# A change to a kernel

A Trainium2 kernel in Tile for eight cores. Each change is traced through the code before it is run; then its result is given, and at the end why.

## The inputs

From the reference program:

~~~python
kernel_name = 'mk_adj_resnorm_d4_adj_r2_2de0ff'
~~~

The reference program's inputs, by name, type and shape, before any split over the cores:

~~~text
x: bfloat16 [8, 1024, 128]
adj: bfloat16 [1024, 1024]
L0_gnn_W: bfloat16 [128, 128]
L0_gnn_b_lin: bfloat16 [128]
L0_gnn_b: bfloat16 [128]
L1_gnn_W1: bfloat16 [128, 256]
L1_gnn_W2: bfloat16 [256, 512]
L1_gnn_W3: bfloat16 [512, 128]
L2_gnn_W1: bfloat16 [256, 128]
L2_gnn_b1: bfloat16 [256]
L2_gnn_g1: bfloat16 [256]
L2_gnn_be1: bfloat16 [256]
L2_gnn_W2: bfloat16 [128, 256]
L2_gnn_b2: bfloat16 [128]
L2_gnn_g2: bfloat16 [128]
L2_gnn_be2: bfloat16 [128]
L3_gnn_W: bfloat16 [128, 384]
~~~

## The kernel

This version passes the check below. Parts that the changes do not touch are left out, as marked.

~~~python
import numpy as np
import concourse.bass as bass
import concourse.tile as tile
from concourse import mybir
BF = mybir.dt.bfloat16
F = mybir.dt.float32
U32 = mybir.dt.uint32
AF = mybir.ActivationFunctionType
ALU = mybir.AluOpType
AX = mybir.AxisListType
ET = mybir.EngineType
EPS = 1e-5
GROUPS = [list(range(8))]
SAFE = 24414.0 / 2
SHIFT = 25.0
LO, HI = 4.0e-36, 2.0e37
def input_shard_spec():
    return {"x": (("core_a", "core_b", "hbm"), None, None)}
def kernel(tc, ins, outs):
    with tc.manual_schedule(engines={ET.PE, ET.Activation, ET.DVE, ET.Pool, ET.SP}):
        body(tc, ins, outs)
def body(tc, ins, outs):
    nc = tc.nc
    out = outs[0]
    PE, ACT, DVE, POOL = nc.tensor, nc.scalar, nc.vector, nc.gpsimd
    PSUM = bass.MemoryType.PSUM
    pid = POOL.partition_id()
    def mm(o, l, r, start, stop, skip=False):
        return PE.matmul(o, l, r, start=start, stop=stop, skip_group_check=skip)
    def sl(c, w=512):
        return slice(c * w, c * w + w)
    with tc.tile_pool(name="cst", bufs=1) as cst:
        sbg = tc.tile_pool(name="sb0", bufs=1, side="right")
        sb = sbg.__enter__()
        ACT.preload_act_table_set("natural_log_exp_and_others")
        ident = cst.tile([128, 128], BF, name="ident")
        DVE.memset(ident[:], 1.0)
        POOL.affine_select(out=ident[:], in_=ident[:], compare_op=ALU.is_equal, fill=0.0, base=0,
                           pattern=[[-1, 128]], channel_multiplier=1)
        onesf = cst.tile([128, 1], F, name="onesf")
        DVE.memset(onesf[:], 1.0)
        minus = cst.tile([128, 1], F, name="minus")
        DVE.memset(minus[:], -1.0)
        lbias = cst.tile([128, 1], F, name="lbias")
        DVE.memset(lbias[:], -SHIFT)
        nident = cst.tile([128, 128], BF, name="nident")
        POOL.tensor_scalar(nident[:], ident[:], -2.0 ** 60, 0.0, ALU.mult, ALU.add)
        ones = cst.tile([128, 128], BF, name="ones")
        DVE.memset(ones[:], 1.0)
        epst = cst.tile([128, 1], F, name="epst")
        DVE.memset(epst[:], EPS)
        xn = cst.tile([128, 8, 128], BF, name="xn")
        xv = ins["x"][0].rearrange("(p t) c -> p t c", t=8)
        nc.sync.dma_start(out=xn[:, 0:4, :], in_=xv[:, 0:4, :])
        nc.scalar.dma_start(out=xn[:, 4:8, :], in_=xv[:, 4:8, :])
        W0 = cst.tile([128, 128], BF, name="W0")
        nc.scalar.dma_start(out=W0[:], in_=ins["L0_gnn_W"][:, :])
        def col(name, key, k, eng):
            t = cst.tile([128, k], BF, name=name)
            eng.dma_start(out=t[:], in_=ins[key].rearrange("(k p) -> p k", p=128))
            return t
        Aall = cst.tile([128, 8, 1024], BF, name="Aall")
        A = [Aall[:, t, :] for t in range(8)]
# ... lines 64 to 68 left out
        brow = cst.tile([128, 2, 128], BF, name="brow")
        nc.scalar.dma_start(out=brow[:, 0, :], in_=ins["L0_gnn_b_lin"].rearrange("(o c) -> o c", o=1).broadcast_to([128, 128]))
        nc.scalar.dma_start(out=brow[:, 1, :], in_=ins["L0_gnn_b"].rearrange("(o c) -> o c", o=1).broadcast_to([128, 128]))
        W1 = cst.tile([128, 256], BF, name="W1")
        nc.sync.dma_start(out=W1[:], in_=ins["L1_gnn_W1"][:, :])
        W2 = cst.tile([128, 2, 512], BF, name="W2")
        nc.sync.dma_start(out=W2[:], in_=ins["L1_gnn_W2"].rearrange("(k p) h -> p k h", p=128))
        W3 = cst.tile([128, 4, 128], BF, name="W3")
        nc.sync.dma_start(out=W3[:], in_=ins["L1_gnn_W3"].rearrange("(k p) h -> p k h", p=128))
        B1 = cst.tile([128, 2, 128], BF, name="B1")
        nc.sync.dma_start(out=B1[:], in_=ins["L2_gnn_W1"].rearrange("(k p) h -> p k h", p=128))
        B2 = cst.tile([128, 256], BF, name="B2")
        nc.sync.dma_start(out=B2[:], in_=ins["L2_gnn_W2"][:, :])
        WQ = cst.tile([128, 384], BF, name="WQ")
# ... lines 83 to 87 left out
        ATall = cst.tile([128, 8, 1024], BF, name="ATall")
        AT = [ATall[:, m, :] for m in range(8)]
        x1 = cst.tile([128, 8, 128], BF, name="x1")
        x2 = cst.tile([128, 8, 128], BF, name="x2")
        xs = cst.tile([128, 8, 128], BF, name="xs")
        x3 = cst.tile([128, 8, 128], BF, name="x3")
        qT = cst.tile([128, 1024], BF, name="qT")
        kT = cst.tile([128, 1024], BF, name="kT")
        va = cst.tile([128, 8, 4, 33], BF, name="va")
        DVE.memset(va[:, :, :, 32:33], 1.0)
        ha = cst.tile([128, 8, 129], BF, name="ha")
        DVE.memset(ha[:, :, 128:129], 1.0)
        def w8():
            return sb.tile([128, 1024], BF, name="w8", bufs=16)
        def gather(dst, src, name):
            with tc.collective(replica_groups=GROUPS, shared_outs=[dst], sems=1, stream=name) as cc:
                (recv,) = cc.sems
                cc.remote_dma_broadcast_einops(dst, src, remote_sem=recv, repeat="R p f -> S p R f")
                cc.wait_inc(recv, 16, acquire=[dst])
        class LN:
            def __init__(self, T):
                self.T = T
                self.st = sb.tile([128, T, 6], F, name="ln_st", bufs=3)
                self.mv = sb.tile([128, T, 2], F, name="ln_mv", bufs=6)
                self.rs = sb.tile([128, T], F, name="ln_rs", bufs=3)
                self.nm = None
            def stats(self, t, z):
                DVE.bn_stats(self.st[:, t, :], z)
            def aggr(self):
                for t in range(self.T):
                    DVE.bn_aggr(self.mv[:, t, :], self.st[:, t, :])
            def rstd(self, aggr=True):
                if aggr:
                    self.aggr()
                ACT.activation(self.rs[:], self.mv[:, :, 1], AF.Ln, bias=epst[:])
                ACT.activation(self.rs[:], self.rs[:], AF.Exp, scale=-0.5)
            def act_bias(self):
                self.nm = sb.tile([128, self.T], F, name="ln_nm", bufs=3)
                DVE.scalar_tensor_tensor(self.nm[:], self.mv[:, :, 0], -1.0, self.rs[:], ALU.mult, ALU.mult)
            def apply(self, t, z, res, eng):
                if eng is ACT:
                    ACT.activation(res, z, AF.Identity, bias=self.nm[:, t:t + 1], scale=self.rs[:, t:t + 1])
                else:
                    eng.tensor_scalar(res, z, self.mv[:, t, 0:1], self.rs[:, t:t + 1], ALU.subtract, ALU.mult)
        with tc.tile_pool(name="ps", bufs=1, space=PSUM) as ps:
            count = [0]
            def bk(i, shape=(512,), dt=F):
                count[0] += 1
                return ps.tile([128, *shape], dt, name=f"bk{count[0]}", offset=2048 * i)
            def pair(i):
                return [bk(i)[:], bk(i + 1)[:]]
            def warm(n, i):
                p = bk(i, (128,))
                for _ in range(n):
                    mm(p[:], ones[:], ones[:], True, True)
            warm(19, 7)
            xT = sb.tile([128, 8, 128], BF, name="xT")
            hT = sb.tile([128, 8, 128], BF, name="hT")
            hTn = hT[:].rearrange("d t p -> d p t")
            pb = [bk(c, (1024,), BF) for c in range(2)]
            for c in range(2):
                for j in range(4):
                    PE.transpose(pb[c][:, sl(j, 128)], xn[:, 4 * c + j, :], ident[:])
            xTf = xT[:].rearrange("c t p -> c (t p)")
            DVE.tensor_scalar(xTf[:, sl(0)].bitcast(U32), pb[0][:, sl(0)].bitcast(U32), 0, None, ALU.bitwise_or)
            ACT.copy(xTf[:, sl(1)], pb[1][:, sl(0)])
            hTf = hT[:].rearrange("c t p -> c (t p)")
            for c in range(2):
                p = bk(2 + c)
                mm(p[:], W0[:], xTf[:, sl(c)], True, True)
                if c == 0:
                    DVE.tensor_scalar(hTf[:, sl(c)], p[:], blin[:], None, ALU.add)
                else:
                    ACT.activation(hTf[:, sl(c)], p[:], AF.Identity, bias=blin[:])
            for c in range(2):
                p = bk(c)
                for j in range(4):
                    t = 4 * c + j
                    mm(p[:, sl(j, 128)], xT[:, t, :], W0[:], True, True)
                ACT.copy(ha[:, 4 * c:4 * c + 4, 0:128], p[:].rearrange("p (t c) -> p t c", c=128))
            bsum = sb.tile([128, 128], F, name="bsum")
            xb = sb.tile([128, 8, 128], F, name="xb")
            w0 = sb.tile([128, 8, 128], F, name="w0")
            z0 = sb.tile([128, 8, 128], F, name="z")
            Mk = sb.tile([128, 8, 1024], BF, name="Mk")
            hsq = sb.tile([128, 8, 128], F, name="hsq")
            dtmp = sb.tile([128, 8, 128], BF, name="dtmp")
            dA = sb.tile([128, 8], F, name="dA")
            fl = sb.tile([128, 8], F, name="fl")
            loff = sb.tile([128, 8], F, name="loff")
            lsum = sb.tile([128, 8], F, name="lsum")
            rin = sb.tile([128, 8], F, name="rin")
            s1 = sb.tile([128, 8], F, name="s1")
            s2 = sb.tile([128, 8], F, name="s2")
            for c in range(2):
                POOL.tensor_tensor(hsq[:, 4 * c:4 * c + 4, :], hT[:, 4 * c:4 * c + 4, :], hT[:, 4 * c:4 * c + 4, :], ALU.mult)
            def turn_adj(t, eng):
                p = bk(4 + t % 2, (8, 128), BF)
                for m in range(8):
                    PE.transpose(p[:, m, :], A[t][:, m::8], ident[:])
                d = ATall[:, :, sl(t, 128)]
                if eng is ACT:
                    ACT.copy(d, p[:])
                else:
                    DVE.tensor_scalar(d.bitcast(U32), p[:].bitcast(U32), 0, None, ALU.bitwise_or)
            def l0_limit(t, eng):
                eng.tensor_scalar(Mk[:, :, sl(t, 128)], ATall[:, :, sl(t, 128)], 2.0 ** 127, 0.0, ALU.mult, ALU.add)
            def l0_diag(ts):
                for t in ts:
                    POOL.tensor_tensor(dtmp[:, t, :], A[t][:, t::8], ident[:], ALU.mult)
            def l0_self(c):
                cs = slice(4 * c, 4 * c + 4)
                p = bk(7 if c == 0 else 4, (2, 4))
                for j in range(4):
                    mm(p[:, 0, j:j + 1], hsq[:, 4 * c + j, :], onesf[:], True, True)
                for j in range(4):
                    mm(p[:, 1, j:j + 1], dtmp[:, 4 * c + j, :], ones[:, 0:1], True, True)
                DVE.tensor_copy(dA[:, cs], p[:, 1, :])
                DVE.scalar_tensor_tensor(fl[:, cs], p[:, 0, :], -SHIFT, dA[:, cs], ALU.add, ALU.mult)
                ACT.activation(fl[:, cs], fl[:, cs], AF.Exp, scale=-1.0)
            units0 = [(0, 4, 2, m) for m in range(0, 8, 2)] + [(4, 2, 4, m) for m in (0, 4)] + [(6, 2, 4, m) for m in (0, 4)]
            E0, P0, O0 = {}, {}, {}
            def l0_first(n):
                t0, nt, mp, m0 = units0[n]
                w = 128 * nt
                S = bk(2 * (n % 2), (mp, w))
                for i in range(mp):
                    m = m0 + i
                    mine = t0 <= m < t0 + nt
                    bank = 512 // w
                    mm(S[:, i, :], hT[:, m, :], hTf[:, 128 * t0:128 * t0 + w], i % bank == 0, not mine, skip=True)
                    if mine:
                        mm(S[:, i, sl(m - t0, 128)], nident[:], ident[:], False, True, skip=True)
                E0[n] = w8()[:].rearrange("p (i w) -> p i w", i=mp)
                ACT.activation(E0[n], S[:], AF.Exp, bias=lbias[:])
            def l0_mask(n):
                t0, nt, mp, m0 = units0[n]
                w = 128 * nt
                P0[n] = w8()[:].rearrange("p (i w) -> p i w", i=mp)
                DVE.tensor_tensor(P0[n], E0[n], Mk[:, m0:m0 + mp, 128 * t0:128 * t0 + w], ALU.min)
            def l0_second(n):
                t0, nt, mp, m0 = units0[n]
                if m0 == 0:
                    O0[t0] = bk(6, (770,)) if t0 == 0 else bk(4 if t0 == 4 else 5, (258,))
                o = O0[t0]
                for i in range(mp):
                    for j in range(nt):
                        f = 512 * (j // 2) + 129 * (j % 2)
                        mm(o[:, f:f + 129], P0[n][:, i, sl(j, 128)], ha[:, m0 + i, :], m0 + i == 0 and j % 2 == 0, m0 + i == 7, skip=True)
            lns = [LN(4), LN(2), LN(2)]
            def l0_out(t0):
                l = lns[(0, 0, 1, 2)[t0 // 2]]
                nt = l.T
                cs = slice(t0, t0 + nt)
                o = O0[t0]
                for g in range(nt // 2):
                    DVE.tensor_copy(loff[:, t0 + 2 * g:t0 + 2 * g + 2], o[:, 512 * g + 128:512 * g + 258:129])
                DVE.tensor_tensor(lsum[:, cs], loff[:, cs], fl[:, cs], ALU.mult)
                DVE.tensor_tensor(lsum[:, cs], lsum[:, cs], dA[:, cs], ALU.add)
                DVE.reciprocal(rin[:, cs], lsum[:, cs])
                DVE.tensor_tensor(s2[:, cs], rin[:, cs], dA[:, cs], ALU.mult)
                DVE.tensor_tensor(s1[:, cs], rin[:, cs], fl[:, cs], ALU.mult)
                for j in range(nt):
                    DVE.scalar_tensor_tensor(w0[:, t0 + j, :], ha[:, t0 + j, 0:128], s2[:, t0 + j:t0 + j + 1], xb[:, t0 + j, :], ALU.mult, ALU.add)
                yield
                for j in range(nt):
                    f = 512 * (j // 2) + 129 * (j % 2)
                    DVE.scalar_tensor_tensor(z0[:, t0 + j, :], o[:, f:f + 128], s1[:, t0 + j:t0 + j + 1], w0[:, t0 + j, :], ALU.mult, ALU.add)
                    l.stats(j, z0[:, t0 + j, :])
                    if j == 1:
                        yield
                l.rstd()
                if t0 == 0:
                    for j in range(4):
                        l.apply(j, z0[:, j, :], x1[:, j, :], POOL)
                else:
                    l.act_bias()
                    l.apply(0, z0[:, t0, :], x1[:, t0, :], DVE)
                    l.apply(1, z0[:, t0 + 1, :], x1[:, t0 + 1, :], ACT)
            POOL.tensor_tensor(bsum[:], brow[:, 0, :], brow[:, 1, :], ALU.add)
            l0_diag(range(4))
            turn_adj(0, DVE)
            turn_adj(1, ACT)
            l0_limit(0, DVE)
            turn_adj(2, DVE)
            l0_limit(1, POOL)
            l0_first(0)
            turn_adj(3, DVE)
            l0_limit(2, DVE)
            l0_limit(3, DVE)
            for t in range(4):
                POOL.tensor_tensor(xb[:, t, :], xn[:, t, :], bsum[:], ALU.add)
            l0_diag(range(4, 8))
            l0_first(1)
            l0_self(0)
            l0_mask(0)
            def late(t):
                turn_adj(t, DVE)
                l0_limit(t, POOL)
            steps = {2: [lambda: late(4)], 3: [lambda: late(5)], 4: [lambda: late(6)],
                     5: [lambda: late(7), lambda: l0_self(1), lambda: [
                         POOL.tensor_tensor(xb[:, t, :], xn[:, t, :], bsum[:], ALU.add) for t in range(4, 8)]]}
            todo = []
            for i in range(2, 12):
                if i < 8:
                    l0_first(i)
                for step in steps.get(i, ()):
                    step()
                if i < 9:
                    l0_mask(i - 1)
                if i == 9:
                    p2 = pair(6)
                    for m in range(4):
                        for c in range(2):
                            mm(p2[c], x1[:, m, :], AT[m][:, sl(c)], m == 0, False)
                if 0 <= i - 2 < 8:
                    l0_second(i - 2)
                if todo:
                    if next(todo[0], "end") == "end":
                        todo.pop(0)
                if i - 2 in (3, 5, 7):
                    todo.append(l0_out({3: 0, 5: 4, 7: 6}[i - 2]))
            for g in todo:
                for _ in g:
                    pass
            junk = sb.tile([128, 1024], BF, name="junk")
            dsum = sb.tile([128, 8], F, name="dsum")
            both = [sb.tile([128, 1024], F, name="both", bufs=3) for t in range(8)]
            def degrees(ts, eng):
                for t in ts:
                    if eng is ACT:
                        ACT.activation(junk[:], both[t][:], AF.Identity, accum_out=dsum[:, t:t + 1])
                    else:
                        DVE.reduce_sum(dsum[:, t:t + 1], both[t][:], axis=AX.X)
            B1T = cst.tile([128, 256], BF, name="B1T")
            B2T = cst.tile([128, 2, 128], BF, name="B2T")
            def contract(p, lhs, rhs, m0=0):
                for m in range(m0, 6):
                    for c in range(2):
                        mm(p[c], lhs(m), rhs[m][:, sl(c)], m == 0, False)
                for c in range(2):
                    for m in (6, 7):
                        mm(p[c], lhs(m), rhs[m][:, sl(c)], False, m == 7)
            gT = w8()
            contract(p2, lambda m: x1[:, m, :], AT, 4)
            pw = bk(4, (1024,), BF)
            for k in range(2):
                PE.transpose(pw[:, sl(k, 128)], B1[:, k, :], ident[:])
                PE.transpose(pw[:, sl(2 + k, 128)], B2[:, sl(k, 128)], ident[:])
            bd = sb.tile([128, 2, 128], BF, name="bd")
            POOL.memset(bd[:], 0.0)
            for h in range(4):
                POOL.memset(bd[32 * h:32 * h + 32, :, sl(h, 32)], 1.0)
            pg = bk(5, (2, 128))
            for k in range(2):
                mm(pg[:, k, :], WQ[:, sl(k, 128)], WQ[:, sl(k, 128)], True, True)
            ACT.copy(gT[:, sl(0)], p2[0])
            DVE.tensor_copy(gT[:, sl(1)], p2[1])
            G = sb.tile([128, 2, 128], BF, name="G")
            DVE.tensor_tensor(G[:], pg[:], bd[:], ALU.mult)
            h1 = sb.tile([128, 8, 256], BF, name="h1")
            for k in range(4):
# ... lines 350 to 354 left out
                if k % 2 == 0:
                    ACT.activation(o, pk[:], AF.Relu)
                else:
                    DVE.tensor_scalar(o, pk[:], 0.0, None, ALU.max)
            ACT.copy(B1T[:], pw[:, 0:256])
            ACT.copy(B2T[:], pw[:, 256:512].rearrange("p (k c) -> p k c", c=128))
            g2T = [w8() for k in range(2)]
            pg = bk(5, (2, 128))
            for k in range(2):
                mm(pg[:, k, :], G[:, k, :], G[:, 1 - k, :], True, True)
            GG = sb.tile([128, 2, 128], BF, name="GG")
            ACT.copy(GG[:], pg[:])
            X = sb.tile([128, 128], F, name="X")
            tr = sb.tile([128, 1], F, name="tr")
            trb = sb.tile([128, 3], BF, name="trb")
            pts = sb.tile([128, 3], F, name="pts")
            ok = sb.tile([128, 8], F, name="ok")
            chk = sb.tile([128, 1024], BF, name="chk")
            cnt = sb.tile([128, 1], F, name="cnt")
            cnts = sb.tile([128, 8], F, name="cnts")
            cnt1 = sb.tile([128, 1], F, name="cnt1")
            redoi = sb.tile([128, 1], mybir.dt.int32, name="redoi")
            mine = Aall[:, bass.ds(pid, 1), :].rearrange("p o m -> p (o m)")
            POOL.tensor_scalar(chk[:], mine, 0.0, 1.0, ALU.is_equal, ALU.mult)
            POOL.tensor_tensor(chk[:], chk[:], mine, ALU.add)
            ACT.activation(chk[:], chk[:], AF.Square, bias=minus[:], accum_out=cnt[:])
            gather(cnts[:].rearrange("p (r o) -> p r o", o=1), cnt[:], "chk")
            for t in range(8):
                POOL.tensor_tensor(both[t][:], A[t], AT[t], ALU.add)
            def flags():
                DVE.reduce_sum(cnt1[:], cnts[:], axis=AX.X)
                DVE.tensor_scalar(ok[:], loff[:], HI, None, ALU.is_le)
                DVE.scalar_tensor_tensor(ok[:], lsum[:], LO, ok[:], ALU.is_ge, ALU.mult)
                for l, t in zip(lns, (0, 4, 6)):
                    o = ok[:, t:t + l.T]
                    DVE.scalar_tensor_tensor(o, l.mv[:, :, 1], 1.0e30, o, ALU.is_le, ALU.mult)
                DVE.reduce_sum(bad[:], ok[:], axis=AX.X)
                DVE.tensor_scalar(bad[:], bad[:], -1.0, 8.0, ALU.mult, ALU.add)
                DVE.tensor_tensor(trb[:, 1:2], bad[:], cnt1[:], ALU.add)
                DVE.tensor_copy(trb[:, 2:3], cnt1[:])
            good = sb.tile([128, 1], F, name="good")
            bad = sb.tile([128, 1], F, name="bad")
            badi = sb.tile([128, 1], mybir.dt.int32, name="badi")
            WQs = cst.tile([128, 128], BF, name="WQs")
            for k in range(2):
                pg = pair(6 - 2 * k)
                contract(pg, lambda m: h1[:, m, sl(k, 128)], AT)
                if k == 0:
                    px = bk(0, (2, 128))
                    for i in range(2):
                        mm(px[:, i, :], GG[:, 1 - i, :], GG[:, i, :], True, True)
                    ACT.copy(X[:], px[:, 0, :])
                if k == 1:
                    flags()
                if k == 0:
                    DVE.tensor_tensor(X[:], X[:], px[:, 1, :], ALU.mult)
                    DVE.reduce_sum(tr[:], X[:], axis=AX.X)
                    DVE.tensor_copy(trb[:, 0:1], tr[:])
                else:
                    pt = bk(3, (3,))
                    mm(pt[:], ones[:], trb[:], True, True)
                ACT.copy(g2T[k][:, sl(0)], pg[0])
                DVE.tensor_copy(g2T[k][:, sl(1)], pg[1])
            h2T = [w8() for k in range(4)]
            pq = {}
            def w2(q, k):
                for c in range(2):
                    mm(pq[q][c], W2[:, k, sl(q, 128)], g2T[k][:, sl(c)], k == 0, k == 1)
            def relu2(q):
                ACT.activation(h2T[q][:, sl(0)], pq[q][0], AF.Relu)
                DVE.tensor_scalar(h2T[q][:, sl(1)], pq[q][1], 0.0, None, ALU.max)
            pq[0] = pair(0)
            w2(0, 0)
            DVE.tensor_copy(pts[:], pt[:])
            pq[1] = pair(2)
            w2(1, 0)
            w2(0, 1)
            relu2(0)
            degrees((0, 1), ACT)
            w2(1, 1)
            relu2(1)
            degrees((2, 3), DVE)
            DVE.tensor_scalar(good[:], pts[:, 2:3], 0.0, None, ALU.is_equal)
            DVE.scalar_tensor_tensor(good[:], pts[:, 0:1], SAFE, good[:], ALU.is_lt, ALU.mult)
            DVE.tensor_scalar(redoi[:], pts[:, 1:2], 0.0, None, ALU.not_equal)
            DVE.tensor_scalar(bad[:], good[:], -1.0, 1.0, ALU.mult, ALU.add)
            DVE.tensor_copy(badi[:], bad[:])
            DVE.tensor_scalar(WQs[:], WQ[:, 0:128], good[:], None, ALU.mult)
            DVE.tensor_scalar(bad[:], bad[:], 2.0 ** 100, None, ALU.mult)
            DVE.tensor_scalar(va[:, :, :, 32:33], va[:, :, :, 32:33], bad[:], None, ALU.add)
            pq[2] = pair(4)
            w2(2, 0)
            w2(2, 1)
            relu2(2)
            degrees((4,), DVE)
            degrees((5,), ACT)
            pq[3] = pair(6)
            w2(3, 0)
            w2(3, 1)
            relu2(3)
            degrees((6,), DVE)
            degrees((7,), ACT)
            s3 = sb.tile([128, 8, 128], BF, name="s3")
            for c in range(2):
                p = bk(c)
                for q in range(4):
                    for j in range(4):
                        mm(p[:, sl(j, 128)], h2T[q][:, sl(4 * c + j, 128)], W3[:, q, :], q == 0 and j == 0, q == 3, skip=True)
                (ACT.copy if c == 0 else DVE.tensor_copy)(s3[:, 4 * c:4 * c + 4, :].rearrange("p t c -> p (t c)"), p[:])
            deg = sb.tile([128, 8], F, name="deg")
            DVE.scalar_tensor_tensor(deg[:], dsum[:], 1.0, dA[:], ALU.add, ALU.subtract)
            dinv = cst.tile([128, 8], F, name="dinv")
            ACT.activation(dinv[:], deg[:], AF.Ln)
            ACT.activation(dinv[:], dinv[:], AF.Exp, scale=-0.5)
            dhi = sb.tile([128, 8], BF, name="dhi")
            dlo = sb.tile([128, 8], F, name="dlo")
            DVE.tensor_copy(dhi[:], dinv[:])
            DVE.tensor_tensor(dlo[:], dinv[:], dhi[:], ALU.subtract)
            dd = sb.tile([128, 2, 1024], BF, name="dd")
            for t in range(8):
                POOL.tensor_scalar(dd[:, 0, sl(t, 128)], ident[:], dinv[:, t:t + 1], 0.0, ALU.mult, ALU.add)
                POOL.tensor_scalar(dd[:, 1, sl(t, 128)], ident[:], dlo[:, t:t + 1], 0.0, ALU.mult, ALU.add)
            pz = [bk(2 + i, (256,)) for i in range(4)]
            za = [pz[t // 2][:, sl(t % 2, 128)] for t in range(8)]
            for t in range(8):
                mm(za[t], ident[:], x1[:, t, :], t % 2 == 0, False, skip=True)
            for ts, ms in ((range(4), range(4)), (range(4), range(4, 8)), (range(4, 8), range(8))):
                for t in ts:
                    for m in ms:
                        mm(za[t], AT[m][:, sl(t, 128)], s3[:, m, :], False, m == 7, skip=True)
            rd = sb.tile([128, 8], F, name="rd")
            nmd = sb.tile([128, 8], F, name="nmd")
            ls = [LN(4), LN(4)]
            def l1_norm():
                for c in range(2):
# ... lines 490 to 493 left out
                    l.rstd()
                    DVE.tensor_tensor(rd[:, cs], l.rs[:], dinv[:, cs], ALU.mult)
                    DVE.scalar_tensor_tensor(nmd[:, cs], l.mv[:, :, 0], -1.0, rd[:, cs], ALU.mult, ALU.mult)
                    for j in range(2):
                        t = 4 * c + j
                        DVE.tensor_scalar(xs[:, t, :], za[t], l.mv[:, j, 0:1], rd[:, t:t + 1], ALU.subtract, ALU.mult)
                        t += 2
                        ACT.activation(xs[:, t, :], za[t], AF.Identity, bias=nmd[:, t:t + 1], scale=rd[:, t:t + 1])
            redo_flag = nc.values_load(redoi[0:1, 0:1], min_val=0, max_val=1)
            l1_norm()
            def redo():
                sq = Mk
                DVE.tensor_tensor(sq[:], ATall[:], ATall[:], ALU.mult)
                qt = sb.tile([128, 128], BF, name="redo_q")
                sm = sb.tile([128, 16], F, name="redo_s")
                zt = sb.tile([128, 128], F, name="redo_z")
                ex, ext = [sb.tile([128, 1024], BF, name=f"redo{i}") for i in range(2)]
                big = sb.tile([128, 1024], F, name="T", bufs=2)
                with tc.For_i(0, 8, 1) as t:
                    ACT.copy(qt[:], hT[:, bass.ds(t, 1), :].rearrange("d o p -> d (o p)"))
                    S = bk(0, (1024,))
                    for c in range(2):
                        mm(S[:, sl(c)].rearrange("d (p t) -> d p t", t=8), qt[:], hTn[:, sl(c, 64), :], True, True)
                    DVE.tensor_tensor(big[:], S[:], Aall[:, bass.ds(t, 1), :].rearrange("p o m -> p (o m)"), ALU.mult)
                    DVE.tensor_scalar(junk[:], big[:], 0.0, None, ALU.is_equal)
                    DVE.scalar_tensor_tensor(big[:], junk[:], -1.0e16, big[:], ALU.mult, ALU.add)
                    DVE.reduce_max(sm[:, 0:1], big[:], axis=AX.X)
                    DVE.tensor_scalar(sm[:, 1:2], sm[:, 0:1], -1.0, None, ALU.mult)
                    ACT.activation(ex[:], big[:], AF.Exp, bias=sm[:, 1:2])
                    p = bk(6, (1024,), BF)
                    for m in range(8):
                        PE.transpose(p[:, sl(m, 128)], ex[:, m::8], ident[:])
                    ACT.copy(ext[:], p[:])
                    o = bk(7, (129,))
                    for m in range(8):
                        mm(o[:], ext[:, sl(m, 128)], ha[:, m, :], m == 0, m == 7)
                    DVE.reciprocal(sm[:, 2:3], o[:, 128:129])
                    DVE.scalar_tensor_tensor(zt[:], o[:, 0:128], sm[:, 2:3], xb[:, bass.ds(t, 1), :].rearrange("p o c -> p (o c)"), ALU.mult, ALU.add)
                    DVE.bn_stats(sm[:, 4:10], zt[:])
                    DVE.bn_aggr(sm[:, 10:12], sm[:, 4:10])
                    ACT.activation(sm[:, 12:13], sm[:, 11:12], AF.Ln, bias=epst[:])
                    ACT.activation(sm[:, 12:13], sm[:, 12:13], AF.Exp, scale=-0.5)
                    DVE.tensor_scalar(x1[:, bass.ds(t, 1), :].rearrange("p o c -> p (o c)"), zt[:], sm[:, 10:11], sm[:, 12:13], ALU.subtract, ALU.mult)
                S2 = [sq[:, m, :] for m in range(8)]
                p = pair(6)
                contract(p, lambda m: x1[:, m, :], S2)
                for c in range(2):
                    DVE.tensor_copy(gT[:, sl(c)], p[c])
                for k in range(4):
                    p = bk(k % 2)
                    for j in range(2):
                        mm(p[:, sl(j, 256)], gT[:, sl(2 * k + j, 128)], W1[:], True, True)
                    DVE.tensor_scalar(h1[:, 2 * k:2 * k + 2, :].rearrange("p t c -> p (t c)"), p[:], 0.0, None, ALU.max)
                for k in range(2):
                    p = pair(6 * k)
                    contract(p, lambda m: h1[:, m, sl(k, 128)], S2)
                    for c in range(2):
                        DVE.tensor_copy(g2T[k][:, sl(c)], p[c])
                for q in range(4):
                    p = pair(6 * (q % 2))
                    for c in range(2):
                        for k in range(2):
                            mm(p[c], W2[:, k, sl(q, 128)], g2T[k][:, sl(c)], k == 0, k == 1)
                        DVE.tensor_scalar(h2T[q][:, sl(c)], p[c], 0.0, None, ALU.max)
                for c in range(2):
                    p = bk(c)
                    for q in range(4):
                        for j in range(4):
                            mm(p[:, sl(j, 128)], h2T[q][:, sl(4 * c + j, 128)], W3[:, q, :], q == 0 and j == 0, q == 3, skip=True)
                    DVE.tensor_copy(s3[:, 4 * c:4 * c + 4, :].rearrange("p t c -> p (t c)"), p[:])
                for t in range(8):
                    mm(za[t], ident[:], x1[:, t, :], t % 2 == 0, False, skip=True)
                for t in range(8):
                    for m in range(8):
                        mm(za[t], S2[m][:, sl(t, 128)], s3[:, m, :], False, m == 7, skip=True)
                l1_norm()
            with tc.If(redo_flag == 1):
                redo()
            def x2_apply(c, engines):
                ls[c].act_bias()
                for j, e in enumerate(engines):
                    ls[c].apply(j, za[4 * c + j], x2[:, 4 * c + j, :], e)
            x2_apply(0, (DVE, DVE, ACT, ACT))
            agc = w8()
            af = sb.tile([128, 1024], F, name="T", bufs=2)
            ref = sb.tile([128, 1], F, name="ref")
            nref = sb.tile([128, 1], F, name="nref")
            rhl = sb.tile([128, 2], BF, name="rhl")
            dB = sb.tile([128, 1024], F, name="T", bufs=2)
            p2 = pair(0)
            for m in range(4):
                for c in range(2):
                    mm(p2[c], xs[:, m, :], AT[m][:, sl(c)], m == 0, False, skip=True)
            for h in range(2):
                p = bk(6 + h)
                for s in range(2):
                    mm(p[:], ones[:], dd[:, s, sl(h)], s == 0, s == 1)
                ACT.copy(dB[:, sl(h)], p[:])
            for c in range(2):
                for m in range(4, 8):
                    mm(p2[c], xs[:, m, :], AT[m][:, sl(c)], False, False, skip=True)
                for j in range(4):
                    mm(p2[c][:, sl(j, 128)], xs[:, 4 * c + j, :], ident[:], False, j == 3, skip=True)
# ... lines 597 to 615 left out
            wr = sb.tile([128, 2], F, name="wr")
            def batch_stats(tiles, K, tag, shift=None):
                st = sb.tile([128, K, 3], F, name=f"bst{tag}")
                DVE.memset(st[:, :, 0:1], 1.0)
                raw = sb.tile([128, K, 2, 6], F, name=f"braw{tag}")
# ... lines 621 to 629 left out
                al = sb.tile([128, 8, K * 3], F, name=f"ball{tag}")
                gather(al[:], st[:].rearrange("p k s -> p (k s)"), "bn" + tag)
                mv = sb.tile([128, K, 2], F, name=f"bmv{tag}")
                for k in range(K):
                    DVE.bn_aggr(mv[:, k, :], al[:, :, 3 * k:3 * k + 3])
                rs = sb.tile([128, K], F, name=f"brs{tag}")
# ... lines 636 to 639 left out
            sc = sb.tile([128, 2], F, name="sc")
            tb = sb.tile([128, 2], F, name="tb")
# ... lines 642 to 659 left out
            sc2 = sb.tile([128, 1], F, name="sc2")
            tb2 = sb.tile([128, 1], F, name="tb2")
            flag = nc.values_load(badi[0:1, 0:1], min_val=0, max_val=1)
            nm2 = sb.tile([128, 1], F, name="nm2")
# ... lines 664 to 676 left out
            for j in range(4):
                ls[1].stats(j, za[4 + j])
            def x3_apply(c, j, eng):
                ls[c].apply(j, za[4 * c + j], x3[:, 4 * c + j, :], eng)
            ls[0].act_bias()
# ... lines 682 to 686 left out
            def turn_x3(c, i):
                p = bk(i, (1024,), BF)
                for j in range(4):
                    PE.transpose(p[:, sl(j, 128)], x3[:, 4 * c + j, :], ident[:])
                DVE.tensor_scalar(x3T[:, sl(c)].bitcast(U32), p[:, sl(0)].bitcast(U32), 0, None, ALU.bitwise_or)
            def proj(c, i, w, dst, copy):
                p = bk(i)
                mm(p[:], w[:], x3T[:, sl(c)], True, True)
                copy(dst[:, sl(c)], p[:])
            def proj_v(c, i):
                p = bk(i)
                for j in range(4):
                    t = 4 * c + j
                    mm(p[:, sl(j, 128)], x3T[:, sl(t, 128)], WQ[:, 256:384], True, True)
                DVE.tensor_copy(va[:, 4 * c:4 * c + 4, :, 0:32], p[:].rearrange("p (t h d) -> p t h d", t=4, h=4))
# ... lines 702 to 709 left out
            SCALE = float(1.0 / np.sqrt(32.0))
            ov = out.rearrange("b (p t) c -> p b t c", t=8)
            fin = cst.tile([128, 8, 128], BF, name="fin")
# ... lines 713 to 716 left out
            def first(n):
                t0, nt, mp, hp2, m0 = units[n]
                w = 128 * nt
                cols = slice(128 * t0, 128 * t0 + w)
                S = bk(2 * (n % 3), (2, mp, w))
                for i in range(mp):
                    for h in range(2):
                        r = 32 * (2 * hp2 + h)
                        mm(S[:, h, i, :], kT[r:r + 32, sl(m0 + i, 128)], qT[r:r + 32, cols], True, True)
                E = w8()[:].rearrange("p (h i w) -> p h i w", h=2, i=mp)
                ACT.activation(E, S[:], AF.Exp, scale=SCALE)
                Et[n] = E
            def mask(n):
                t0, nt, mp, hp2, m0 = units[n]
                w = 128 * nt
                cols = slice(128 * t0, 128 * t0 + w)
                E = Et[n]
                P = Pt[n] = w8()[:].rearrange("p (h i w) -> p h i w", h=2, i=mp)
                mk = ATall[:, m0:m0 + mp, cols]
                DVE.tensor_tensor(P, E, mk[:, None].broadcast_to([128, 2, mp, w]), ALU.mult)
            def second(n):
                t0, nt, mp, hp2, m0 = units[n]
                P = Pt[n]
                if m0 == 0:
                    acs[t0, hp2] = bk(6 + hp2, (4, 2, 33))
                    if hp2 == 0:
                        z3s[t0] = sb.tile([128, nt, 128], F, name=f"z3_{t0}")
# ... lines 744 to 750 left out
            def finish(t0, nt, hp2):
# ... lines 752 to 754 left out
                ri = sb.tile([128, 4, 2], F, name="ri", bufs=2)
# ... lines 756 to 774 left out
                ev = cst.tile([128, 8, 128 * nt], BF, name=f"ev{t0}")
# ... lines 776 to 778 left out
            x3r = sb.tile([128, 8, 128], F, name="z")
            POOL.tensor_copy(x3r[:], x3[:])
            def careful():
                def wide(i):
                    return sb.tile([128, 1024], BF, name=("P", "PT")[i % 2], bufs=2)
                xc, qc, kc, vc = wide(0), wide(1), wide(0), wide(1)
                pc, tcm = [sb.tile([128, 1024], BF, name=f"careful{i}") for i in range(2)]
                miss = junk
                qt = sb.tile([128, 128], BF, name="careful_q")
                small = sb.tile([128, 4], F, name="careful_s")
                big = sb.tile([128, 1024], F, name="T", bufs=2)
# ... lines 790 to 804 left out
                with tc.For_i(0, 8, 1) as t:
                    DVE.tensor_scalar(miss[:], Aall[:, bass.ds(t, 1), :].rearrange("p o m -> p (o m)"), 0.0, None, ALU.is_equal)
                    ACT.copy(qt[:], qc[:, bass.ds(t * 128, 128)])
                    for h in range(4):
                        r = slice(32 * h, 32 * h + 32)
                        S = bk(4, (1024,))
# ... lines 811 to 860 left out
~~~

## The check

Each version is built for the chip and then run in the instruction-level simulator with its race detector on. The run must end, and the outputs must be finite and agree with the reference within bounds. A version can fail by a data race, a semaphore race, a deadlock, NaN or inf, wrong values, a read of memory that it has not written, or a refusal by the build. The simulator fills memory that was never written with NaN and refuses most reads of bytes that still belong to an earlier tile. Tile gives a tile its slot at its first write; tiles of one tag take their slots in the order in which the code first writes them, while other ready work may be reordered; a deadlock over slots is found when the kernel is built.

## Change 1, to the kernel above

~~~diff
--- before.py
+++ after.py
@@ -152,19 +152,20 @@
             DVE.tensor_scalar(xTf[:, sl(0)].bitcast(U32), pb[0][:, sl(0)].bitcast(U32), 0, None, ALU.bitwise_or)
             ACT.copy(xTf[:, sl(1)], pb[1][:, sl(0)])
             hTf = hT[:].rearrange("c t p -> c (t p)")
-            for c in range(2):
+            def hx(c):
                 p = bk(2 + c)
                 mm(p[:], W0[:], xTf[:, sl(c)], True, True)
                 if c == 0:
                     DVE.tensor_scalar(hTf[:, sl(c)], p[:], blin[:], None, ALU.add)
                 else:
                     ACT.activation(hTf[:, sl(c)], p[:], AF.Identity, bias=blin[:])
-            for c in range(2):
-                p = bk(c)
-                for j in range(4):
-                    t = 4 * c + j
-                    mm(p[:, sl(j, 128)], xT[:, t, :], W0[:], True, True)
-                ACT.copy(ha[:, 4 * c:4 * c + 4, 0:128], p[:].rearrange("p (t c) -> p t c", c=128))
+            def hnat():
+                for c in range(2):
+                    p = bk(6 + c)
+                    for j in range(4):
+                        t = 4 * c + j
+                        mm(p[:, sl(j, 128)], xT[:, t, :], W0[:], True, True)
+                    ACT.copy(ha[:, 4 * c:4 * c + 4, 0:128], p[:].rearrange("p (t c) -> p t c", c=128))
             bsum = sb.tile([128, 128], F, name="bsum")
             xb = sb.tile([128, 8, 128], F, name="xb")
             w0 = sb.tile([128, 8, 128], F, name="w0")
@@ -179,12 +180,17 @@
             rin = sb.tile([128, 8], F, name="rin")
             s1 = sb.tile([128, 8], F, name="s1")
             s2 = sb.tile([128, 8], F, name="s2")
-            for c in range(2):
+            def l0_square(c):
                 POOL.tensor_tensor(hsq[:, 4 * c:4 * c + 4, :], hT[:, 4 * c:4 * c + 4, :], hT[:, 4 * c:4 * c + 4, :], ALU.mult)
+            turned = {}
             def turn_adj(t, eng):
-                p = bk(4 + t % 2, (8, 128), BF)
+                p = turned[t] = bk(4 + t % 2, (8, 128), BF)
                 for m in range(8):
                     PE.transpose(p[:, m, :], A[t][:, m::8], ident[:])
+                if eng is not None:
+                    evac(t, eng)
+            def evac(t, eng):
+                p = turned[t]
                 d = ATall[:, :, sl(t, 128)]
                 if eng is ACT:
                     ACT.copy(d, p[:])
@@ -202,6 +208,7 @@
                     mm(p[:, 0, j:j + 1], hsq[:, 4 * c + j, :], onesf[:], True, True)
                 for j in range(4):
                     mm(p[:, 1, j:j + 1], dtmp[:, 4 * c + j, :], ones[:, 0:1], True, True)
+                yield
                 DVE.tensor_copy(dA[:, cs], p[:, 1, :])
                 DVE.scalar_tensor_tensor(fl[:, cs], p[:, 0, :], -SHIFT, dA[:, cs], ALU.add, ALU.mult)
                 ACT.activation(fl[:, cs], fl[:, cs], AF.Exp, scale=-1.0)
@@ -247,6 +254,7 @@
                 DVE.reciprocal(rin[:, cs], lsum[:, cs])
                 DVE.tensor_tensor(s2[:, cs], rin[:, cs], dA[:, cs], ALU.mult)
                 DVE.tensor_tensor(s1[:, cs], rin[:, cs], fl[:, cs], ALU.mult)
+                yield
                 for j in range(nt):
                     DVE.scalar_tensor_tensor(w0[:, t0 + j, :], ha[:, t0 + j, 0:128], s2[:, t0 + j:t0 + j + 1], xb[:, t0 + j, :], ALU.mult, ALU.add)
                 yield
@@ -258,37 +266,49 @@
                         yield
                 l.rstd()
                 if t0 == 0:
+                    l.act_bias()
                     for j in range(4):
-                        l.apply(j, z0[:, j, :], x1[:, j, :], POOL)
+                        l.apply(j, z0[:, j, :], x1[:, j, :], (POOL, ACT)[j % 2])
                 else:
                     l.act_bias()
                     l.apply(0, z0[:, t0, :], x1[:, t0, :], DVE)
                     l.apply(1, z0[:, t0 + 1, :], x1[:, t0 + 1, :], ACT)
+            def xbias(ts):
+                for t in ts:
+                    POOL.tensor_tensor(xb[:, t, :], xn[:, t, :], bsum[:], ALU.add)
             POOL.tensor_tensor(bsum[:], brow[:, 0, :], brow[:, 1, :], ALU.add)
-            l0_diag(range(4))
-            turn_adj(0, DVE)
-            turn_adj(1, ACT)
-            l0_limit(0, DVE)
+            selfs = [l0_self(0), l0_self(1)]
+            turn_adj(0, None)
+            l0_diag((0,))
+            hx(0)
+            turn_adj(1, None)
+            hx(1)
+            evac(0, DVE)
+            xbias(range(2))
+            l0_diag((1, 2))
+            l0_first(0)
+            l0_square(0)
+            evac(1, ACT)
+            l0_limit(0, POOL)
             turn_adj(2, DVE)
-            l0_limit(1, POOL)
-            l0_first(0)
+            l0_first(1)
             turn_adj(3, DVE)
             l0_limit(2, DVE)
             l0_limit(3, DVE)
-            for t in range(4):
-                POOL.tensor_tensor(xb[:, t, :], xn[:, t, :], bsum[:], ALU.add)
-            l0_diag(range(4, 8))
-            l0_first(1)
-            l0_self(0)
+            l0_limit(1, POOL)
+            hnat()
+            l0_diag((3,))
+            next(selfs[0])
             l0_mask(0)
-            def late(t):
-                turn_adj(t, DVE)
-                l0_limit(t, POOL)
-            steps = {2: [lambda: late(4)], 3: [lambda: late(5)], 4: [lambda: late(6)],
-                     5: [lambda: late(7), lambda: l0_self(1), lambda: [
-                         POOL.tensor_tensor(xb[:, t, :], xn[:, t, :], bsum[:], ALU.add) for t in range(4, 8)]]}
+            l0_square(1)
+            steps = {2: [lambda: turn_adj(4, ACT), lambda: l0_limit(4, POOL), lambda: next(selfs[0], 0)],
+                     3: [lambda: turn_adj(5, DVE), lambda: l0_limit(5, POOL)],
+                     4: [lambda: turn_adj(6, ACT), lambda: l0_limit(6, POOL), lambda: xbias((2, 3))],
+                     5: [lambda: turn_adj(7, DVE), lambda: l0_limit(7, POOL),
+                         lambda: l0_diag(range(4, 8)), lambda: next(selfs[1]), lambda: xbias(range(4, 8))],
+                     6: [lambda: next(selfs[1], 0)]}
             todo = []
-            for i in range(2, 12):
+            for i in range(2, 11):
                 if i < 8:
                     l0_first(i)
                 for step in steps.get(i, ()):
@@ -300,25 +320,24 @@
                     for m in range(4):
                         for c in range(2):
                             mm(p2[c], x1[:, m, :], AT[m][:, sl(c)], m == 0, False)
-                if 0 <= i - 2 < 8:
+                if i < 10:
                     l0_second(i - 2)
                 if todo:
                     if next(todo[0], "end") == "end":
                         todo.pop(0)
                 if i - 2 in (3, 5, 7):
                     todo.append(l0_out({3: 0, 5: 4, 7: 6}[i - 2]))
+            pdeg = bk(3, (8,))
+            for t in range(8):
+                for m in range(8):
+                    mm(pdeg[:, t:t + 1], AT[m][:, sl(t, 128)], ones[:, 0:1], t == 0 and m == 0, False, skip=True)
+                    mm(pdeg[:, t:t + 1], A[m][:, t::8], ones[:, 0:1], False, m == 7, skip=True)
+            deg = sb.tile([128, 8], F, name="deg")
             for g in todo:
                 for _ in g:
                     pass
+            DVE.tensor_tensor(deg[:], pdeg[:], dA[:], ALU.subtract)
             junk = sb.tile([128, 1024], BF, name="junk")
-            dsum = sb.tile([128, 8], F, name="dsum")
-            both = [sb.tile([128, 1024], F, name="both", bufs=3) for t in range(8)]
-            def degrees(ts, eng):
-                for t in ts:
-                    if eng is ACT:
-                        ACT.activation(junk[:], both[t][:], AF.Identity, accum_out=dsum[:, t:t + 1])
-                    else:
-                        DVE.reduce_sum(dsum[:, t:t + 1], both[t][:], axis=AX.X)
             B1T = cst.tile([128, 256], BF, name="B1T")
             B2T = cst.tile([128, 2, 128], BF, name="B2T")
             def contract(p, lhs, rhs, m0=0):
@@ -379,8 +398,6 @@
             POOL.tensor_tensor(chk[:], chk[:], mine, ALU.add)
             ACT.activation(chk[:], chk[:], AF.Square, bias=minus[:], accum_out=cnt[:])
             gather(cnts[:].rearrange("p (r o) -> p r o", o=1), cnt[:], "chk")
-            for t in range(8):
-                POOL.tensor_tensor(both[t][:], A[t], AT[t], ALU.add)
             def flags():
                 DVE.reduce_sum(cnt1[:], cnts[:], axis=AX.X)
                 DVE.tensor_scalar(ok[:], loff[:], HI, None, ALU.is_le)
@@ -430,10 +447,8 @@
             w2(1, 0)
             w2(0, 1)
             relu2(0)
-            degrees((0, 1), ACT)
             w2(1, 1)
             relu2(1)
-            degrees((2, 3), DVE)
             DVE.tensor_scalar(good[:], pts[:, 2:3], 0.0, None, ALU.is_equal)
             DVE.scalar_tensor_tensor(good[:], pts[:, 0:1], SAFE, good[:], ALU.is_lt, ALU.mult)
             DVE.tensor_scalar(redoi[:], pts[:, 1:2], 0.0, None, ALU.not_equal)
@@ -446,14 +461,10 @@
             w2(2, 0)
             w2(2, 1)
             relu2(2)
-            degrees((4,), DVE)
-            degrees((5,), ACT)
             pq[3] = pair(6)
             w2(3, 0)
             w2(3, 1)
             relu2(3)
-            degrees((6,), DVE)
-            degrees((7,), ACT)
             s3 = sb.tile([128, 8, 128], BF, name="s3")
             for c in range(2):
                 p = bk(c)
@@ -461,10 +472,8 @@
                     for j in range(4):
                         mm(p[:, sl(j, 128)], h2T[q][:, sl(4 * c + j, 128)], W3[:, q, :], q == 0 and j == 0, q == 3, skip=True)
                 (ACT.copy if c == 0 else DVE.tensor_copy)(s3[:, 4 * c:4 * c + 4, :].rearrange("p t c -> p (t c)"), p[:])
-            deg = sb.tile([128, 8], F, name="deg")
-            DVE.scalar_tensor_tensor(deg[:], dsum[:], 1.0, dA[:], ALU.add, ALU.subtract)
             dinv = cst.tile([128, 8], F, name="dinv")
-            ACT.activation(dinv[:], deg[:], AF.Ln)
+            ACT.activation(dinv[:], deg[:], AF.Ln, bias=onesf[:])
             ACT.activation(dinv[:], dinv[:], AF.Exp, scale=-0.5)
             dhi = sb.tile([128, 8], BF, name="dhi")
             dlo = sb.tile([128, 8], F, name="dlo")
~~~

### Trace

1. The diff, hunk by hunk.
 - `hx(c)` and `hnat()` become functions. `hx` stays on banks 2 and 3. `hnat` moves from banks 0 and 1 to 6 and 7 and writes `ha`.
 - `l0_square(c)` becomes a function (`hsq`, Pool). `turn_adj` may leave its copy to `evac` (banks 4 and 5, dict `turned`).
 - `l0_self` gains a `yield` between its matmuls (bank 7 or 4) and its reads.
 - `l0_out` gains a `yield` after `s1`, before `w0`.
 - For `t0 == 0`, `act_bias` is called (tag `ln_nm`, bufs=3) and odd `j` go to ACT.
 - The issue order is rewritten: `xbias`, `selfs`, `steps`, `range(2, 11)` and `if i < 10`.
 - `pdeg` (bank 3, 8 floats) replaces `both`, `dsum` and `degrees`; `deg` moves up.
 - `Ln` takes `bias=onesf[:]` in place of the added 1.0.

2. `hx` and `hnat`. Are the banks free? Banks 2 and 3 have no earlier tile. Bank 6 is new, and bank 7 held only the `warm` tile, which nothing reads. `l0_first(0)` takes banks 0 and 1 after `pb` was copied to `xT`. `l0_first(0)` reads `hT` tiles 0 and 1 and `hTf[:, 0:512]`, all written by `hx(0)`. `ha` is written by `hnat()` before `l0_second(0)` at i = 2. These close.

3. `turn_adj` with `None`. `turned[0]` sits in bank 4 until `evac(0, DVE)`, and `turned[1]` in bank 5 until `evac(1, ACT)`. `turn_adj(2, DVE)` takes bank 4 after the first of these, and `turn_adj(3, DVE)` takes bank 5 after the second. `l0_limit(0, POOL)` follows `evac(0)`, and `l0_limit(1, POOL)` follows `evac(1)`. Pool touches only SBUF in these calls, which matches the rule that it has no PSUM access. Closed.

4. `l0_self(0)`. Its first `next` issues matmuls into bank 7 that read `hsq` 0..3 (`l0_square(0)` issued) and `dtmp` 0..3 (diagonals 0, then 1 and 2, then 3 issued). The bank's `hnat` tile has its ACT copy issued before. Does `l0_second(0)` overwrite bank 7 with its `bk(6, (770,))` (3080 bytes, banks 6 and 7) before the reads? At i = 2 the steps run before `l0_second(0)`, and the third of them, `next(selfs[0], 0)`, issues the DVE reads. Closed.

5. `l0_self(1)`. At i = 5 it takes bank 4 after tile 6 was copied at i = 4. `hsq` 4..7 comes from `l0_square(1)`, and `dtmp` 4..7 from the preceding step. At i = 6 the reads are issued in the steps, ahead of `l0_second(4)`, which puts `O0[4]` in bank 4. Closed.

6. Masks. At i = 2 `l0_mask(1)` needs limits 0..3, all issued. At i = 5 `l0_mask(4)` needs `Mk` columns 512:768, limits 4 and 5, issued at i = 2 and 3. At i = 7 `l0_mask(6)` needs limits 6 and 7, issued at i = 4 and 5. Closed.

7. The extra `yield` in `l0_out`. How many calls of `next` does one generator now need? For `t0 == 0` the yields are: after `s1` (new), after `w0`, and at `j == 1`. The fourth call finishes z for j = 2 and 3, runs `l.rstd()` and applies `x1`. Before the change three calls sufficed.

8. The loop by hand. At i = 5, `i - 2 = 3`, so `l0_out(0)` is appended after that trip's `if todo`. Calls then go:
 - i = 6: call 1, up to `s1`.
 - i = 7: call 2, the `w0` lines; `xb` 2 and 3 were issued at i = 4.
 - i = 8: call 3, `z0` for j = 0 and 1, stopping at `if j == 1: yield`.
 - i = 9: call 4, `z0` for 2 and 3, `rstd`, `act_bias`, `apply` into `x1[:, 0..3, :]`.
 In the old count, the last call fell at i = 8.

9. Who reads `x1` at i = 9? Within one trip the order is `l0_first`, steps, `l0_mask`, `if i == 9:`, `l0_second`, `if todo`. The block `if i == 9:` issues `mm(p2[c], x1[:, m, :], AT[m][:, sl(c)], m == 0, False)` for m = 0..3. It is unchanged and precedes the `next` of the same trip. The only printed writes of `x1` up to there are the `l.apply` lines of `l0_out`, and none has been issued. `x1` is a `cst` tile with no memset. So the eight matmuls read `x1` tiles 0..3 with no earlier write in the program.

10. Could dependency tracking repair it? Tile derives a read's producer from earlier accesses in program order. With no earlier write there is nothing to wait for; the later `apply` calls are instead ordered behind these reads. Manual scheduling over the five listed engines keeps the written order within each engine, and nothing printed moves the reads behind the writes.

11. The same trip on banks 6 and 7. `p2 = pair(6)` takes them while `O0[0]` still has reads to come: call 4 reads `o[:, 512:640]` and `o[:, 641:769]`, which lie in bank 7. Does this form a cycle? If `p2[1]` waits for `O0[0]` to be released, the awaited DVE reads need `w0`, `s1` and the finished sums, none of which needs `p2`. So the bank wait alone need not deadlock. With `x1`, a slot given at first write, while that write is ordered behind a read of the slotless tile, could be reported as a cycle by the build; the printed code does not decide that. The root remains the read of `x1` before its write.

12. The other generators. `l0_out(4)` is appended at i = 7 and `l0_out(6)` at i = 9. Call 4 at i = 9 exhausts the first, which is popped; `l0_out(4)` gets a call at i = 10, and the final loop drains the rest. Their `x1` tiles 4..7 are read by `contract(p2, ..., 4)` after that loop. Closed.

13. `pdeg`. Bank 3 last held half of the unit 7 scores, already read by ACT's exponential. One start is set at t = 0, m = 0; other columns find cleared bits, overwrite, then accumulate, as the Trainium skill's PSUM page states for a bank-wide clear. `AT[m][:, sl(t, 128)]` gives the row sums of tile t and `A[m][:, t::8]` the column sums, equal to the old `both` sums. `dA` is complete when subtracted, and `onesf` restores the +1. Closed.

14. `act_bias` for `lns[0]` makes three `ln_nm` tiles in this phase with bufs=3. All operands are SBUF fp32, and `nm` is written before the ACT applies. Closed.

15. Weighing. The fault is fixed by the loop count on every schedule: an added `yield` delays the `x1` write from i = 8 to the end of i = 9, while its reader stays at the front of i = 9. The forecast is a read of memory never written. A slot deadlock at build or a NaN from the unwritten bytes are the less likely ways for the same fault to be reported.

Verdict before the run: it reads memory that it has not written, or goes out of bounds (chance of passing: 4 in 100).

### Result

The version read memory that it had not written, or went out of bounds.

~~~text
concourse.bass_interp.WorkerFailure: Worker process crashed during simulation: 1 (exit code 1), 2 (exit code 1), 3 (exit code 1), 4 (exit code 1), 5 (exit code 1), 6 (exit code 1), 7 (exit code 1), 8 (exit code 1)
Worker 1 raised RuntimeError: Attempt to read data for sbuf tensor x1_160 (id: 29) accessed memory that's uninitialized
(The other workers' errors are in this exception's `raised`, and on stderr.)
~~~

## Trying a fix

Steps 8 and 9 already found this fault. The message's `x1_160` is the `x1` tile whose parts 0..3 are read by the `if i == 9:` matmuls, ahead of call 4 of `l0_out(0)`; workers 1 to 8 all report it. The reader has to move one trip later.

~~~diff
--- before.py
+++ after.py
@@ -316,5 +316,5 @@
                 if i < 9:
                     l0_mask(i - 1)
-                if i == 9:
+                if i == 10:
                     p2 = pair(6)
                     for m in range(4):
~~~

At i = 9 call 4 writes `x1` 0..3 and issues the last reads of `O0[0]`; at i = 10, the last trip of `range(2, 11)`, `pair(6)` takes banks 6 and 7 behind them. `contract` still continues at m = 4 after the drain, and the added `yield` stays. The first fault may have hidden one in `pdeg`, whose accumulation starts once for eight columns in bank 3, or in a left-out line. Both seem small risks. Chance of passing: 88 in 100.

The patched version passed the check.

The run confirms that the reads of `x1` 0..3 now follow their writes, and that no second fault hid behind the first; the patched version was not run on a chip. The message prints only worker 1's error; of the other seven workers it shows only exit code 1, so that all eight report the same read is inferred. The patch cures the order. It keeps the added `yield` and gives up only the place of these eight matmuls ahead of `l0_second(7)`. Placing the block behind the `if todo:` lines at i = 9 would also put the writes first (not run).

## Why change 1 failed

The deciding rule is in the code and the message: a read issued before the first write has no producer to wait for, and here the simulator refuses it as uninitialized. Before the change two yields put the last call for `t0 == 0` at i = 8, one trip ahead of the reader. That protected these lines. A chip would be harmed too (not run): TensorE would multiply stale SBUF bytes into `p2`, which feeds `gT`.

The trace in hindsight. The trace's forecast was right. Steps 7 to 9 decided it and hold: four calls are needed and the reader stands ahead of the fourth.

The result settles the doubt of steps 11 and 15: the version built and reached simulation, so no slot deadlock was found at build, and the checker named the read itself rather than a NaN. Step 10's ordering by program order fits that message. The first doubt in step 11, about banks 6 and 7, is gone in the patched version, where `pair(6)` is issued at i = 10, after the first generator has ended. Its pass also bears out step 13 on `pdeg`, which the try's forecast had named as a risk.

To carry over. When a `yield` is added to a generator that a loop advances a fixed number of times per trip, recount the trip in which its last segment runs and compare it with the first trip that reads what that segment writes, including the order within the trip.
